# First full version of a two-layer graph-attention block with residual layernorms: weight folding, projection, four-head dense attention and score-weighted attention, as hand-synchronised engine programs

A Trainium2 kernel in raw Bass, reviewed for correctness before it was run.

## The reference

~~~python
import numpy as np
import jax
import jax.numpy as jnp
def _softmax(x, axis=-1):
    return jax.nn.softmax(x, axis=axis)
def _gelu(x):
    return jax.nn.gelu(x, approximate=True)
def _silu(x):
    return jax.nn.silu(x)
def _sigmoid(x):
    return jax.nn.sigmoid(x)
def _layernorm(x, axis=-1, eps=1e-5):
    m = jnp.mean(x, axis=axis, keepdims=True)
    v = jnp.var(x, axis=axis, keepdims=True)
    return (x - m) / jnp.sqrt(v + eps)
def _scatter_add(tgt, idx, src, axis=0):
    return tgt.at[idx].add(src)
def _segment_sum(src, seg, n):
    return jax.ops.segment_sum(src, seg, n)
kernel_name = 'mk_adj_resnorm_d2_adj_256_b71803'
def setup_inputs(seed: int = 0):
    np.random.seed(seed)
    _w = jnp.asarray
    def _rec_inputs():
        import jax
        import jax.numpy as jnp
        _gk = jax.random.key(seed)
        x = -0.000929 + 1 * jax.random.normal(jax.random.fold_in(_gk, 1), (8192, 256), jnp.float32)
        _a = jax.random.bernoulli(jax.random.fold_in(_gk, 2), 0.00195312, (8192, 8192))
        _a = jnp.logical_or(_a, jnp.swapaxes(_a, -1, -2))
        _a = jnp.logical_or(_a, jnp.eye(8192, dtype=bool))
        _af = _a.astype(jnp.float32)
        _af = _af * jax.random.uniform(jax.random.fold_in(_gk, 3), (8192, 8192), jnp.float32, 0.05, 5.41998)
        adj = _af
        return x, adj
    x, adj = _rec_inputs()
    def _L0_gnn_setup():
        import jax, jax.numpy as jnp
        import numpy as np
        N = 4096
        IN_DIM = 256
        H = 4
        D = 64
        NEG_SLOPE = 0.2
        key = jax.random.key(seed)
        k_h, k_adj, k_zero, k_W, k_a = jax.random.split(key, 5)
        h = jax.random.normal(k_h, (N, IN_DIM), dtype=jnp.float32)
        adj = jax.random.normal(k_adj, (N, N), dtype=jnp.float32)
        keep = jax.random.uniform(k_zero, (N, N)) >= 0.3
        adj_bias = jnp.where(keep, adj, 0.0)
        W = jax.random.normal(k_W, (IN_DIM, H * D), dtype=jnp.float32) * 0.05
        a = jax.random.normal(k_a, (H, 2 * D), dtype=jnp.float32) * 0.05
        return {'h': h, 'adj_bias': adj_bias, 'W': W, 'a': a}
    _L0_gnn_all = _L0_gnn_setup()
    _L0_gnn_in = {k: v for k, v in _L0_gnn_all.items() if k in ('W', 'a', )}
    del _L0_gnn_all
    def _L1_gnn_setup():
        import jax, jax.numpy as jnp
        import numpy as np
        N = 8192
        D = 256
        DENSITY = 0.02
        key = jax.random.key(seed)
        k1, k2, k3, k4 = jax.random.split(key, 4)
        inputs = jax.random.normal(k1, (N, D), dtype=jnp.float32)
        vals = jax.random.uniform(k2, (N, N), dtype=jnp.float32, minval=0.1, maxval=1.0)
        mask = jax.random.uniform(k3, (N, N), dtype=jnp.float32) < DENSITY
        adj = jnp.where(mask, vals, 0.0)
        H_v = 0.1 * jax.random.normal(k4, (D, 1), dtype=jnp.float32)
        return {'inputs': inputs, 'adj': adj, 'H_v': H_v}
    _L1_gnn_all = _L1_gnn_setup()
    _L1_gnn_in = {k: v for k, v in _L1_gnn_all.items() if k in ('H_v', )}
    del _L1_gnn_all
    return {
        "x": x,
        "adj": adj,
        "L0_gnn_W": _L0_gnn_in["W"],
        "L0_gnn_a": _L0_gnn_in["a"],
        "L1_gnn_H_v": _L1_gnn_in["H_v"],
    }
def reference(x, adj, L0_gnn_W, L0_gnn_a, L1_gnn_H_v):
    import jax
    import jax.numpy as jnp
    def _L0_gnn_ref(h, adj_bias, W, a):
        import jax, jax.numpy as jnp
        import numpy as np
        N = 4096
        IN_DIM = 256
        H = 4
        D = 64
        NEG_SLOPE = 0.2
        n = h.shape[0]
        Wh = (h @ W).reshape(n, H, D)
        a_i, a_j = (a[:, :D], a[:, D:])
        e_i = jnp.einsum('nhd,hd->nh', Wh, a_i)
        e_j = jnp.einsum('nhd,hd->nh', Wh, a_j)
        e = jax.nn.leaky_relu(e_i[:, None, :] + e_j[None, :, :], NEG_SLOPE)
        mask = (adj_bias == 0.0)[:, :, None]
        e = e + adj_bias[:, :, None]
        e = jnp.where(mask, -jnp.inf, e)
        all_masked = jnp.all(mask, axis=1, keepdims=True)
        self_loop = jnp.eye(n, dtype=bool)[:, :, None]
        e = jnp.where(all_masked & self_loop, 0.0, e)
        alpha = jax.nn.softmax(e, axis=1)
        out = jnp.einsum('ijh,jhd->ihd', alpha, Wh).reshape(n, H * D)
        return jax.nn.elu(out)
    def _L1_gnn_ref(inputs, adj, H_v):
        import jax, jax.numpy as jnp
        import numpy as np
        N = 8192
        D = 256
        DENSITY = 0.02
        scores = jnp.squeeze(inputs @ H_v, -1)
        mask = adj != 0.0
        logits = adj * scores[None, :]
        neg = jnp.asarray(jnp.finfo(logits.dtype).min, logits.dtype)
        logits = jnp.where(mask, logits, neg)
        m = jnp.max(logits, axis=1, keepdims=True)
        e = jnp.where(mask, jnp.exp(logits - m), 0.0)
        s = jnp.sum(e, axis=1, keepdims=True)
        weights = e / jnp.where(s > 0, s, 1.0)
        return weights @ inputs
    x = _layernorm(x + _L0_gnn_ref(x, adj, L0_gnn_W, L0_gnn_a), axis=-1)
    x = _layernorm(x + _L1_gnn_ref(x, adj, L1_gnn_H_v), axis=-1)
    return x
_drawn_inputs = setup_inputs
def setup_inputs(seed=0):
    import zlib
    import numpy as np
    out = dict(_drawn_inputs(seed))
    spreads = {}
    factors = {}
    for name, (base, spread) in spreads.items():
        noise = np.random.default_rng([zlib.crc32(name.encode()), seed]).standard_normal(out[name].shape)
        drawn = base * np.exp(spread * noise) if base else spread * noise
        out[name] = jnp.asarray(drawn.astype(out[name].dtype))
    for name, factor in factors.items():
        out[name] = (out[name] * factor).astype(out[name].dtype)
    return out
~~~

## The kernel

A first version; none has passed the check yet.

The kernel folds the attention vectors into the projection weights, so one matmul per row tile yields `Wh` and both score terms. It then runs dense masked softmax attention over 128-row tiles for four heads, adds the residual and normalises. A second attention layer with logits `adj * score` follows. Each softmax row block is exponentiated in place, transposed in groups of four blocks through two PSUM banks, and multiplied against values with an appended ones column, so the denominator comes out of the same accumulation. Counting semaphores, some started at one or two to stand for free buffers, order the engines inside rolled loops.

~~~python
import numpy as np
import concourse.bass as bass
from concourse import mybir
from contextlib import ExitStack
F32 = mybir.dt.float32
I32 = mybir.dt.int32
ALU = mybir.AluOpType
ACT = mybir.ActivationFunctionType
AX = mybir.AxisListType
P = 128
N = 8192
D = 256
H = 4
DH = D // H
T = N // P
HC = DH + 1
KC = D // P
EPS = 1e-5
SLOPE = 0.2
HIDDEN = -3.0e38
SEEN = -1.0e38
class Shared:
    def __init__(self, nc, ctx):
        def sb(name, shape, dt=F32):
            return ctx.enter_context(nc.sbuf_tensor(name, shape, dt))
        self.ident = sb("ident", [P, P])
        self.neg_half = sb("neg_half", [P, 1])
        self.wx = sb("wx", [P, KC, D + 2 * H])
        self.hv = sb("hv", [P, D])
        self.E = sb("E", [P, T, 2 * H])
        self.S = sb("S", [P, T])
        self.x1_dram = nc.dram_tensor("x1_dram", [N, D], F32, kind="Internal").ap()
        self.s_dram = nc.dram_tensor("s_dram", [1, N], F32, kind="Internal").ap()
        self.e_dram = nc.dram_tensor("e_dram", [H, N], F32, kind="Internal").ap()
def setup(nc, sh, W, a, hv):
    with ExitStack() as ctx:
        def sem(name):
            return ctx.enter_context(nc.semaphore(name))
        ab = ctx.enter_context(nc.sbuf_tensor("ab", [P, KC, 2 * H], F32))
        wt = ctx.enter_context(nc.sbuf_tensor("wt", [P, KC, D], F32))
        ps_t = ctx.enter_context(nc.psum_tensor("ps_wt", [P, KC, D], F32))
        ps_a = ctx.enter_context(nc.psum_tensor("ps_wa", [P, KC, 2 * H], F32))
        ab_zero, ident_zero, ident_made = sem("ab_zero"), sem("ident_zero"), sem("ident_made")
        w_loaded, a_loaded, hv_loaded = sem("w_loaded"), sem("a_loaded"), sem("hv_loaded")
        wt_made, wt_copied, wa_made, wa_copied = sem("wt_made"), sem("wt_copied"), sem("wa_made"), sem("wa_copied")
        block = ctx.enter_context(nc.Block())
        @block.sync
        def _(sp):
            for c in range(KC):
                sp.dma_start(sh.wx[:, c, 0:D], W[c * P:(c + 1) * P, :]).then_inc(w_loaded, 16)
            sp.dma_start(sh.hv[:, :], hv.rearrange("d o -> o d").to_broadcast([P, D])).then_inc(hv_loaded, 16)
            sp.wait_ge(ab_zero, 1)
            for h in range(H):
                c, p0 = h * DH // P, h * DH % P
                for side in range(2):
                    sp.dma_start(ab[p0:p0 + DH, c, side * H + h:side * H + h + 1],
                                 a[h:h + 1, side * DH:(side + 1) * DH].rearrange("o d -> d o")).then_inc(a_loaded, 16)
            sp.wait_ge(a_loaded, 16 * 2 * H)
            sp.wait_ge(w_loaded, 16 * KC)
            sp.wait_ge(hv_loaded, 16)
        @block.gpsimd
        def _(pool):
            pool.memset(ab[:, :, :], 0.0).then_inc(ab_zero, 1)
            pool.memset(sh.neg_half[:, :], -0.5)
            pool.memset(sh.ident[:, :], 0.0).then_inc(ident_zero, 1)
            pool.wait_ge(ident_zero, 1)
            pool.affine_select(out=sh.ident[:, :], in_=sh.ident[:, :], compare_op=ALU.not_equal, fill=1.0,
                               base=0, pattern=[[-1, P]], channel_multiplier=1).then_inc(ident_made, 1)
        @block.tensor
        def _(pe):
            pe.wait_ge(ident_made, 1)
            pe.wait_ge(w_loaded, 16 * KC)
            for c in range(KC):
                for b in range(KC):
                    last = pe.transpose(ps_t[:, b, c * P:(c + 1) * P], sh.wx[:, c, b * P:(b + 1) * P], sh.ident[:, :])
            last.then_inc(wt_made, 1)
            pe.wait_ge(wt_copied, 1)
            pe.wait_ge(a_loaded, 16 * 2 * H)
            for c in range(KC):
                for b in range(KC):
                    last = pe.matmul(ps_a[:, c, :], wt[:, b, c * P:(c + 1) * P], ab[:, b, :],
                                     start=(b == 0), stop=(b == KC - 1))
            last.then_inc(wa_made, 1)
        @block.vector
        def _(dve):
            dve.wait_ge(wt_made, 1)
            dve.tensor_copy(wt[:, :, :], ps_t[:, :, :]).then_inc(wt_copied, 1)
            dve.wait_ge(wa_made, 1)
            dve.tensor_copy(sh.wx[:, :, D:D + 2 * H], ps_a[:, :, :]).then_inc(wa_copied, 1)
            dve.wait_ge(wa_copied, 1)
def project(nc, sh, V, x):
    U = 8
    XB = 4
    with ExitStack() as ctx:
        def sem(name):
            return ctx.enter_context(nc.semaphore(name))
        X = ctx.enter_context(nc.sbuf_tensor("x_in", [P, 2, XB, D], F32))
        xt = ctx.enter_context(nc.sbuf_tensor("xt", [P, 2, D], F32))
        ps_x = [ctx.enter_context(nc.psum_tensor(f"ps_x{i}", [P, D], F32)) for i in range(2)]
        ps_w = [ctx.enter_context(nc.psum_tensor(f"ps_w{i}", [P, D + 2 * H], F32)) for i in range(2)]
        x_loaded = [sem(f"x_loaded{k}") for k in range(2)]
        x_used, xt_made = sem("x_used"), sem("xt_made")
        xt_copied, wh_made, wh_copied = sem("xt_copied"), sem("wh_made"), sem("wh_copied")
        block = ctx.enter_context(nc.Block())
        @block.sync
        def _(sp):
            with sp.Fori(0, T // U) as u:
                for k in range(2):
                    sp.wait_ge(x_used, u * 2 + (k + 1))
                    sp.dma_start(X[:, k, :, :],
                                 x[bass.ds((u * U + k * XB) * P, XB * P), :].rearrange("(t p) d -> p t d", p=P)
                                 ).then_inc(x_loaded[k], 16)
            for k in range(2):
                sp.wait_ge(x_loaded[k], 16 * T // U)
        @block.tensor
        def _(pe):
            pe.sem_inc(x_used, 2)
            def transpose_x(u, b):
                if b % XB == 0:
                    pe.wait_ge(x_loaded[b // XB], u * 16 + 16)
                pe.wait_ge(xt_copied, u * U + (b + 1))
                for c in range(KC):
                    last = pe.transpose(ps_x[b % 2][:, c * P:(c + 1) * P],
                                        X[:, b // XB, b % XB, c * P:(c + 1) * P], sh.ident[:, :])
                last.then_inc(xt_made, 1)
                if b % XB == XB - 1:
                    pe.drain().then_inc(x_used, 1)
            with pe.Fori(0, T // U) as u:
                transpose_x(u, 0)
                for b in range(U):
                    if b + 1 < U:
                        transpose_x(u, b + 1)
                    pe.wait_ge(xt_copied, u * U + (b + 3))
                    pe.wait_ge(wh_copied, u * U + (b + 1))
                    for c in range(KC):
                        last = pe.matmul(ps_w[b % 2][:, :], xt[:, b % 2, c * P:(c + 1) * P], sh.wx[:, c, :],
                                         start=(c == 0), stop=(c == KC - 1))
                    last.then_inc(wh_made, 1)
        @block.vector
        def _(dve):
            dve.sem_inc(xt_copied, 2)
            with dve.Fori(0, T // U) as u:
                for b in range(U):
                    dve.wait_ge(xt_made, u * U + (b + 1))
                    dve.tensor_copy(xt[:, b % 2, :], ps_x[b % 2][:, :]).then_inc(xt_copied, 1)
        @block.scalar
        def _(act):
            act.sem_inc(wh_copied, 2)
            with act.Fori(0, T // U) as u:
                for b in range(U):
                    act.wait_ge(wh_made, u * U + (b + 1))
                    act.activation(V[:, bass.ds(u * U + b, 1), :, 0:DH].squeeze(1),
                                   ps_w[b % 2][:, 0:D].rearrange("p (h d) -> p h d", h=H), ACT.Copy)
                    act.activation(sh.E[:, bass.ds(u * U + b, 1), :].squeeze(1),
                                   ps_w[b % 2][:, D:D + 2 * H], ACT.Copy).then_inc(wh_copied, 1)
GB = 4
NG = T // GB
def attend_pe(pe, sh, z, pt, ps_t, acc, n, rhs, z_made, zt_made, pt_copied, pt_used, acc_free, acc_made):
    def transpose_group(g):
        pe.wait_ge(pt_copied, n * NG + (g + 1))
        for b in range(GB):
            j = g * GB + b
            last = pe.transpose(ps_t[g % 2][:, b * P:(b + 1) * P], z[:, j * P:(j + 1) * P], sh.ident[:, :])
        last.then_inc(zt_made, 1)
    pe.wait_ge(z_made, n + 1)
    pe.wait_ge(acc_free, n + 1)
    transpose_group(0)
    for g in range(NG):
        if g + 1 < NG:
            transpose_group(g + 1)
        pe.wait_ge(pt_copied, n * NG + (g + 3))
        for b in range(GB):
            j = g * GB + b
            last = pe.matmul(acc, pt[:, g % 2, b * P:(b + 1) * P], rhs(j), start=(j == 0), stop=(j == T - 1))
        last.then_inc(pt_used, 1)
    pe.drain().then_inc(acc_made, 1)
def attend_act(act, z, neg_max, pt, ps_t, n, z_ready, z_made, zt_made, pt_copied, pt_used):
    act.wait_ge(z_ready, n + 1)
    act.activation(z[:, :], z[:, :], ACT.Exp, bias=neg_max[:, 0:1], scale=1.0).then_inc(z_made, 1)
    for g in range(NG):
        act.wait_ge(zt_made, n * NG + (g + 1))
        act.wait_ge(pt_used, n * NG + (g + 1))
        act.activation(pt[:, g % 2, :], ps_t[g % 2][:, :], ACT.Copy).then_inc(pt_copied, 1)
def layernorm_dve(dve, y, out, st, mv, var_made, rstd_made, count):
    dve.drain()
    dve.bn_stats(st[:, :], y[:, :])
    dve.drain()
    dve.bn_aggr(mv[:, :], st[:, :])
    dve.drain()
    dve.tensor_scalar_add(mv[:, 1:2], mv[:, 1:2], EPS).then_inc(var_made, 1)
    dve.wait_ge(rstd_made, count)
    return dve.tensor_scalar(out[:, :], y[:, :], mv[:, 0:1], mv[:, 1:2], ALU.subtract, ALU.mult)
def rstd_pool(pool, sh, mv, var_made, rstd_made, count):
    pool.wait_ge(var_made, count)
    pool.tensor_tensor(out=mv[:, 1:2], in0=mv[:, 1:2], in1=sh.neg_half[:, :], op=ALU.pow).then_inc(rstd_made, 1)
def general_layer0(nc, sh, V, x, adj):
    with ExitStack() as ctx:
        def sem(name):
            return ctx.enter_context(nc.semaphore(name))
        def sb(name, shape, dt=F32):
            return ctx.enter_context(nc.sbuf_tensor(name, shape, dt))
        A = sb("g0_adj", [P, N])
        z = sb("g0_z", [P, N])
        eb = sb("g0_eb", [P, N])
        xin, agg, ex, y, out1 = (sb(f"g0_{s}", [P, D]) for s in ("x", "agg", "ex", "y", "out"))
        pt = sb("g0_pt", [P, 2, GB * P])
        neg_max, m, own, r = (sb(f"g0_{s}", [P, 1]) for s in ("nm", "m", "own", "r"))
        st, mv, s1 = sb("g0_st", [P, 6]), sb("g0_mv", [P, 2]), sb("g0_s1", [P, 1])
        ps_t = [ctx.enter_context(nc.psum_tensor(f"g0_pst{i}", [P, GB * P], F32)) for i in range(2)]
        acc = ctx.enter_context(nc.psum_tensor("g0_acc", [P, HC], F32))
        e_stored, e_ready = sem("e_stored"), sem("e_ready")
        adj_loaded, x_loaded, eb_loaded = sem("g0_adj_loaded"), sem("g0_x_loaded"), sem("g0_eb_loaded")
        tile_done, eb_used = sem("g0_tile_done"), sem("g0_eb_used")
        z_ready, z_made, zt_made, pt_copied = sem("g0_z_ready"), sem("g0_z_made"), sem("g0_zt_made"), sem("g0_pt_copied")
        pt_used, acc_free, acc_made = sem("g0_pt_used"), sem("g0_acc_free"), sem("g0_acc_made")
        low_made, ex_made, var_made, rstd_made = sem("g0_low"), sem("g0_ex"), sem("g0_var"), sem("g0_rstd")
        x1_made, x1_stored, s_made, s_stored = sem("g0_x1_made"), sem("g0_x1_stored"), sem("g0_s_made"), sem("g0_s_stored")
        block = ctx.enter_context(nc.Block())
        @block.sync
        def _(sp):
            with nc.allow_non_contiguous_dma("e_j as rows, once"):
                for h in range(H):
                    sp.dma_start(sh.e_dram[h, :].rearrange("(t p) -> p t", p=P), sh.E[:, :, H + h]).then_inc(e_stored, 16)
            sp.wait_ge(e_stored, 16 * H)
            with sp.Fori(0, T) as t:
                sp.wait_ge(tile_done, t + 1)
                sp.dma_start(A[:, :], adj[bass.ds(t * P, P), :]).then_inc(adj_loaded, 16)
                sp.dma_start(xin[:, :], x[bass.ds(t * P, P), :]).then_inc(x_loaded, 16)
                for h in range(H):
                    sp.wait_ge(eb_used, t * H + (h + 1))
                    sp.dma_start(eb[:, :], sh.e_dram[h:h + 1, :].to_broadcast([P, N])).then_inc(eb_loaded, 16)
                sp.wait_ge(x1_made, t + 1)
                sp.dma_start(sh.x1_dram[bass.ds(t * P, P), :], out1[:, :]).then_inc(x1_stored, 16)
            sp.wait_ge(x1_stored, 16 * T)
            sp.wait_ge(s_made, T)
            with nc.allow_non_contiguous_dma("the scores as a row, once"):
                sp.dma_start(sh.s_dram[0, :].rearrange("(t p) -> p t", p=P), sh.S[:, :]).then_inc(s_stored, 16)
            sp.wait_ge(s_stored, 16)
        @block.vector
        def _(dve):
            dve.sem_inc(tile_done, 1)
            dve.sem_inc(eb_used, 1)
            dve.sem_inc(acc_free, 1)
            with dve.Fori(0, T) as t:
                dve.wait_ge(adj_loaded, t * 16 + 16)
                dve.tensor_scalar(z[:, :], A[:, :], 0.0, HIDDEN, ALU.is_equal, ALU.mult)
                dve.drain()
                dve.tensor_tensor(out=A[:, :], in0=A[:, :], in1=z[:, :], op=ALU.add)
                dve.drain()
                for h in range(H):
                    dve.wait_ge(eb_loaded, (t * H + h) * 16 + 16)
                    dve.tensor_scalar(z[:, :], eb[:, :], sh.E[:, bass.ds(t, 1), h:h + 1].squeeze(1), None, ALU.add).then_inc(eb_used, 1)
                    dve.drain()
                    dve.scalar_tensor_tensor(out=z[:, :], in0=z[:, :], scalar=SLOPE, in1=z[:, :],
                                             op0=ALU.mult, op1=ALU.max)
                    dve.drain()
                    dve.tensor_tensor(out=z[:, :], in0=z[:, :], in1=A[:, :], op=ALU.add)
                    dve.drain()
                    dve.reduce_max(m[:, :], z[:, :], AX.X)
                    dve.drain()
                    dve.tensor_scalar(own[:, :], m[:, :], SEEN, None, ALU.is_lt)
                    dve.tensor_scalar(neg_max[:, :], m[:, :], -1.0, None, ALU.mult).then_inc(z_ready, 1)
                    dve.wait_ge(acc_made, (t * H + h) + 1)
                    dve.reciprocal(r[:, :], acc[:, DH:HC])
                    dve.tensor_scalar(y[:, 0:DH], V[:, bass.ds(t, 1), h, 0:DH].squeeze(1), own[:, 0:1], None, ALU.mult)
                    dve.tensor_scalar(own[:, :], own[:, :], -1.0, 1.0, ALU.mult, ALU.add)
                    dve.drain()
                    dve.tensor_tensor(out=r[:, :], in0=r[:, :], in1=own[:, :], op=ALU.mult)
                    dve.drain()
                    dve.scalar_tensor_tensor(out=agg[:, h * DH:(h + 1) * DH], in0=acc[:, 0:DH], scalar=r[:, 0:1],
                                             in1=y[:, 0:DH], op0=ALU.mult, op1=ALU.add).then_inc(acc_free, 1)
                    dve.drain()
                dve.tensor_scalar(ex[:, :], agg[:, :], 0.0, None, ALU.min).then_inc(low_made, 1)
                dve.wait_ge(ex_made, t + 1)
                dve.scalar_tensor_tensor(out=y[:, :], in0=agg[:, :], scalar=0.0, in1=ex[:, :], op0=ALU.max, op1=ALU.add)
                dve.drain()
                dve.wait_ge(x_loaded, t * 16 + 16)
                dve.scalar_tensor_tensor(out=y[:, :], in0=y[:, :], scalar=-1.0, in1=xin[:, :], op0=ALU.add, op1=ALU.add).then_inc(tile_done, 1)
                layernorm_dve(dve, y, out1, st, mv, var_made, rstd_made, t + 1)
                dve.drain()
                dve.tensor_tensor_reduce(out=ex[:, :], in0=out1[:, :], in1=sh.hv[:, :], scale=1.0, scalar=0.0,
                                         op0=ALU.mult, op1=ALU.add, accum_out=s1[:, 0:1])
                dve.drain()
                dve.tensor_copy(sh.S[:, bass.ds(t, 1)], s1[:, :]).then_inc(s_made, 1)
                dve.drain().then_inc(x1_made, 1)
                dve.wait_ge(x1_stored, t * 16 + 16)
        @block.gpsimd
        def _(pool):
            with pool.Fori(0, T) as t:
                rstd_pool(pool, sh, mv, var_made, rstd_made, t + 1)
        @block.scalar
        def _(act):
            act.sem_inc(pt_copied, 2)
            with act.Fori(0, T) as t:
                for h in range(H):
                    attend_act(act, z, neg_max, pt, ps_t, t * H + h, z_ready, z_made, zt_made, pt_copied, pt_used)
                act.wait_ge(low_made, t + 1)
                act.activation(ex[:, :], ex[:, :], ACT.Exp).then_inc(ex_made, 1)
        @block.tensor
        def _(pe):
            pe.sem_inc(pt_used, 2)
            with pe.Fori(0, T) as t:
                for h in range(H):
                    attend_pe(pe, sh, z, pt, ps_t, acc[:, :], t * H + h, lambda j: V[:, j, h, :],
                              z_made, zt_made, pt_copied, pt_used, acc_free, acc_made)
def general_layer1(nc, sh, adj, out):
    CH = 2048
    with ExitStack() as ctx:
        def sem(name):
            return ctx.enter_context(nc.semaphore(name))
        def sb(name, shape, dt=F32):
            return ctx.enter_context(nc.sbuf_tensor(name, shape, dt))
        X1 = sb("g1_x1", [P, T, D + 1])
        A = sb("g1_adj", [P, N])
        z = sb("g1_z", [P, N])
        sbc = sb("g1_s", [P, N])
        hide = sb("g1_hide", [P, CH])
        y, out1 = sb("g1_y", [P, D]), sb("g1_out", [P, D])
        pt = sb("g1_pt", [P, 2, GB * P])
        neg_max, m, seen, r = (sb(f"g1_{s}", [P, 1]) for s in ("nm", "m", "seen", "r"))
        st, mv = sb("g1_st", [P, 6]), sb("g1_mv", [P, 2])
        ps_t = [ctx.enter_context(nc.psum_tensor(f"g1_pst{i}", [P, GB * P], F32)) for i in range(2)]
        acc = ctx.enter_context(nc.psum_tensor("g1_acc", [P, D + 1], F32))
        x1_loaded, s_loaded, adj_loaded, adj_used = sem("g1_x1"), sem("g1_s_loaded"), sem("g1_adj_loaded"), sem("g1_adj_used")
        ones_made = sem("g1_ones")
        z_ready, z_made, zt_made, pt_copied = sem("g1_z_ready"), sem("g1_z_made"), sem("g1_zt_made"), sem("g1_pt_copied")
        pt_used, acc_free, acc_made = sem("g1_pt_used"), sem("g1_acc_free"), sem("g1_acc_made")
        var_made, rstd_made, y_made, y_stored = sem("g1_var"), sem("g1_rstd"), sem("g1_y_made"), sem("g1_y_stored")
        block = ctx.enter_context(nc.Block())
        @block.sync
        def _(sp):
            sp.dma_start(X1[:, :, 0:D], sh.x1_dram.rearrange("(t p) d -> p t d", p=P)).then_inc(x1_loaded, 16)
            sp.dma_start(sbc[:, :], sh.s_dram[0:1, :].to_broadcast([P, N])).then_inc(s_loaded, 16)
            with sp.Fori(0, T) as t:
                sp.wait_ge(adj_used, t + 1)
                sp.dma_start(A[:, :], adj[bass.ds(t * P, P), :]).then_inc(adj_loaded, 16)
                sp.wait_ge(y_made, t + 1)
                sp.dma_start(out[bass.ds(t * P, P), :], out1[:, :]).then_inc(y_stored, 16)
            sp.wait_ge(y_stored, 16 * T)
        @block.vector
        def _(dve):
            dve.sem_inc(adj_used, 1)
            dve.sem_inc(acc_free, 1)
            dve.wait_ge(s_loaded, 16)
            dve.wait_ge(x1_loaded, 16)
            with dve.Fori(0, T) as t:
                dve.wait_ge(adj_loaded, t * 16 + 16)
                dve.tensor_tensor(out=z[:, :], in0=A[:, :], in1=sbc[:, :], op=ALU.mult)
                for c in range(N // CH):
                    cs = slice(c * CH, (c + 1) * CH)
                    dve.drain()
                    dve.tensor_scalar(hide[:, :], A[:, cs], 0.0, HIDDEN, ALU.is_equal, ALU.mult)
                    dve.drain()
                    dve.tensor_tensor(out=z[:, cs], in0=z[:, cs], in1=hide[:, :], op=ALU.add)
                dve.drain().then_inc(adj_used, 1)
                dve.reduce_max(m[:, :], z[:, :], AX.X)
                dve.drain()
                dve.tensor_scalar(seen[:, :], m[:, :], SEEN, None, ALU.is_ge)
                dve.tensor_scalar(neg_max[:, :], m[:, :], -1.0, None, ALU.mult).then_inc(z_ready, 1)
                dve.wait_ge(acc_made, t + 1)
                dve.reciprocal(r[:, :], acc[:, D:D + 1])
                dve.drain()
                dve.tensor_tensor(out=r[:, :], in0=r[:, :], in1=seen[:, :], op=ALU.mult)
                dve.drain()
                dve.scalar_tensor_tensor(out=y[:, :], in0=acc[:, 0:D], scalar=r[:, 0:1],
                                         in1=X1[:, bass.ds(t, 1), 0:D].squeeze(1), op0=ALU.mult, op1=ALU.add).then_inc(acc_free, 1)
                layernorm_dve(dve, y, out1, st, mv, var_made, rstd_made, t + 1).then_inc(y_made, 1)
                dve.wait_ge(y_stored, t * 16 + 16)
        @block.gpsimd
        def _(pool):
            pool.memset(X1[:, :, D:D + 1], 1.0).then_inc(ones_made, 1)
            with pool.Fori(0, T) as t:
                rstd_pool(pool, sh, mv, var_made, rstd_made, t + 1)
        @block.scalar
        def _(act):
            act.sem_inc(pt_copied, 2)
            with act.Fori(0, T) as t:
                attend_act(act, z, neg_max, pt, ps_t, t, z_ready, z_made, zt_made, pt_copied, pt_used)
        @block.tensor
        def _(pe):
            pe.sem_inc(pt_used, 2)
            pe.wait_ge(ones_made, 1)
            pe.wait_ge(x1_loaded, 16)
            with pe.Fori(0, T) as t:
                attend_pe(pe, sh, z, pt, ps_t, acc[:, :], t, lambda j: X1[:, j, :],
                          z_made, zt_made, pt_copied, pt_used, acc_free, acc_made)
def general(nc, sh, x, adj, out):
    with nc.sbuf_tensor("V_general", [P, T, H, HC], F32) as V:
        with nc.semaphore("ones_in_v") as ones_in_v, nc.Block() as block:
            @block.gpsimd
            def _(pool):
                pool.memset(V[:, :, :, DH:HC], 1.0).then_inc(ones_in_v, 1)
                pool.wait_ge(ones_in_v, 1)
        project(nc, sh, V, x)
        general_layer0(nc, sh, V, x, adj)
    general_layer1(nc, sh, adj, out)
def program(nc, x, adj, W, a, hv, out):
    with ExitStack() as ctx:
        sh = Shared(nc, ctx)
        setup(nc, sh, W, a, hv)
        general(nc, sh, x, adj, out)
_INS = ['x', 'adj', 'L0_gnn_W', 'L0_gnn_a', 'L1_gnn_H_v']
_OUTS = [((N, D), 'float32')]
def kernel(**inputs):
    import numpy as _np
    import concourse.bacc as _bacc
    from concourse import mybir as _mybir
    from concourse.bass_utils import run_bass_kernel_spmd as _run
    nc = _bacc.Bacc("TRN2", target_bir_lowering=False, num_devices=1)
    arrays, args = {}, []
    for name in _INS:
        a = _np.ascontiguousarray(inputs[name])
        arrays[f"in_{name}_dram"] = a
        args.append(nc.dram_tensor(f"in_{name}_dram", a.shape, _mybir.dt.from_np(a.dtype), kind="ExternalInput").ap())
    for i, (shape, dtype) in enumerate(_OUTS):
        dt = _mybir.dt.from_np(_np.dtype(dtype))
        args.append(nc.dram_tensor(f"out_{i}_dram", shape, dt, kind="ExternalOutput").ap())
    program(nc, *args)
    r = _run(nc, [arrays], core_ids=[0])
    return r.results[0]["out_0_dram"]
~~~

## The check

The check is the build for the chip, then a run in the instruction-level simulator with its race detector on. The run must end, and the outputs must be finite and agree with the reference within bounds. The ways it can end:

A. it passes
B. a data race: two accesses to the same memory (SBUF, PSUM or DRAM) that nothing orders, a PSUM bank conflict among them
C. a semaphore race: a wait that different increments can meet, or an increment or clear that is not ordered with a wait and can change what the wait sees
D. deadlock or hang: instructions wait on each other for ever, whether the build finds the cycle, the simulator stops, or the run times out
E. NaN or inf turns up in an output or on the way
F. wrong values: finite, but they differ from the reference by more than the check allows
G. a read of memory that was never written or still holds another tile's data, or an access out of bounds
H. the build refuses the kernel: no space, an operand or instruction that the hardware rules do not allow, or a check of the builder such as low-precision accumulation
I. the chip stops the program with an error

## The review, before the run

**Space.** Shared tensors take about 6 KB per partition. Layer 0 adds `V_general` 66,560, three 32 KiB rows, `pt` 4,096 and small tiles, about 180 KB in all. Layer 1 comes to about 184 KB. Both fit the roughly 208 KiB usable.

**Setup.** `wt[p,b,i] = W[i, b*P+p]`, and `ab` places head h at block h//2, partition 0 or 64. `wx[:, :, D:]` is therefore `W @ a`, with e_i in columns 0–3 and e_j in 4–7. The `ab` memset precedes its DMAs through `ab_zero`. Every shared DMA count is awaited in full.

**Projection.** For tile i, `xt_copied` starts at 2.
- The transpose waits for i+1, meaning copy i-2 is done. The matmul waits for i+3, meaning copy i is done.
- `wh_copied` at i+1 frees `ps_w[i%2]`.
- Overwriting `xt[i%2]` is gated only by `xt_made` ≥ i+1. Transpose i is issued after matmul i-2, and PE completes in order, so this holds across trips too (transpose 8 follows matmul 7).
- `x_used` starts at 2, and load (u,k) waits for 2u+k+1. Each slot has its own load semaphore, which ends at 128, matching `16 * T // U`.

**Attention pipeline.** With q = n*16+g, the `ps_t` reuse wait is q+1, the `pt` ready wait q+3 and the `pt_used` wait q+1, all consistent with starts of 2. NG is even, so buffer parity carries across heads. Transpose q+1 needs only copy q-1, so there is no cycle. Each `ps_t` fills one bank and `acc` sits in another.

**z, neg_max, acc.** The vector engine rewrites `z` and `neg_max` only after `acc_made`, which follows a PE drain. PE waits for `acc_free`, attached to the last reader of `acc`.

**DMA buffers.**
- `eb` is released by its reader through `eb_used`. `A` and `xin` are released by `tile_done`, attached to the later `xin` read.
- `out1` is protected by `dve.wait_ge(x1_stored, t * 16 + 16)`. Layer 1 does the same with `adj_used` and `y_stored`.
- Only one DMA per loop semaphore is in flight, so no partial count can satisfy a wait.
- All DRAM scratch stores are awaited before they are read.

**Same-engine order.** The Trainium skill's "VectorE: DVE Perf Modes" says a same-engine read-after-write needs a wait or similar. The vector read-after-write pairs have a `drain()` or a semaphore chain between them. One pair has neither: `y[:, 0:DH]` reads `own`, and the next instruction rewrites `own`. is write-after-read, and for this pair is likely safe.

**Numerics.** `HIDDEN` stays finite through every add, and `exp` of it is 0. The diagonal is always nonzero, so every denominator is at least 1. ELU is `max(a,0)+exp(min(a,0))-1`. Variance plus EPS is positive before `pow`. `V` and `X1` ones columns, `E`, `S` and `agg` are all written before use.

**Doubtful places.**
1. Projection PSUM: `ps_x0` and `ps_x1` are 1,024 bytes each, and `ps_w` 1,056. If separate PSUM tensors were packed rather than given a bank each, `ps_x0` and `ps_x1` would share a bank under PE and vector access, and `ps_w1` would straddle a boundary. One bank per tensor removes this. The code does not show the placement.
2. The end of `project`: no engine waits for the last two `wh_copied` increments, while the next block at once issues the DMA from `sh.E[:, :, H + h]`. Setup and the ones block end with explicit waits; this one relies on the block's closing barrier draining ScalarE.
3. Builder rules: a register-indexed pointer scalar `sh.E[:, bass.ds(t, 1), h:h+1]`, the narrow `a` loads without the non-contiguous allowance, and semaphore counts up to 4,098.
4. Semaphores released and allocated anew between phases must start at zero.

The end of `project` deserves the least trust. A barrier that drains the engines closes it, and no definite fault remains in the traced counts.

A 0.43, B 0.20, C 0.06, D 0.06, E 0.02, F 0.03, G 0.03, H 0.16, I 0.01

Forecast: A

## The result

The version passed the check.

## Why

The build, the simulator run and the race detector all accepted this version. No earlier run and no run with a part left out is shown, so the reasons below come from the code.

**Projection ring.** `dve.sem_inc(xt_copied, 2)` starts the count at two. For tile i, the transpose waits for i+1, so copies up to i-2 are done and `ps_x[i % 2]` is free. The matmul waits for i+3, so copy i is done. With i+2 it could read `xt` before its copy finished (not run). Copy i overwrites the `xt` half that matmul i-2 read. It waits for transpose i, which PE issues after that matmul.

**Input slots.** Two loads of `X` can be in flight, and each slot has its own `x_loaded[k]`. Slot k is refilled only after `pe.drain().then_inc(x_used, 1)`. The Trainium skill's "DMA: Bandwidth & Descriptors" says that two DMAs in flight on one semaphore can fill each other's counts. One semaphore for both slots would have opened that race (not run).

**Attention ring.** With q = n*NG+g, the transpose waits for `pt_copied` at q+1, the matmul waits for `pt_copied` at q+3, and ScalarE waits for `pt_used` at q+1. Both counts start at two. Had the transpose also waited for q+3, it would have needed the copy of its own output, a deadlock (not run). NG is 16, so slot parity carries over from one n to the next.

**In-place `z` and `acc`.** ScalarE exponentiates `z` after `z_ready`. VectorE writes `z` again only after `acc_made`, which sits on a PE drain behind all transposes. PE starts the next accumulation only after `acc_free`, attached to the last reader of `acc`.

**Output tile.** `dve.wait_ge(x1_stored, t * 16 + 16)` ends each trip. With it the next layernorm rewrites `out1` only after its store has finished. Layer 1 does the same with `y_stored`.

**Two groups in one tensor.** In setup, `ps_a` takes a group for c = 0 and then one for c = 1. At 64 bytes per partition it fits in one bank. The Trainium skill's "PSUM — Partial Sum Buffer" says a starting matmul clears the written bits of the whole bank but not the data. With `b` as the inner loop, group 0 is complete before group 1 starts, so its sums survive. If the tensor lies in one bank, swapping the loops would make the second matmul of group 0 overwrite its partial sum (not run).

**Numerics.** Subtracting the row maximum makes the largest term exp(0), so the denominator stays well away from zero even in a fully hidden row. `HIDDEN` remains finite through each add.

**Not settled.** The last matmul waits for 64 on `wh_copied`, which ends at 66. No semaphore wait in `project` covers ScalarE's last two tiles before `sh.E` and `V` are used. The pass fits a block end that orders the engines, but the code does not show what the block end emits. It does not show PSUM placement either. The branches for a fully masked row (`own` = 1, `seen` = 0) were not run, because every diagonal entry is nonzero.

## On a chip

A chip run is not shown. Measured `exp` errors on trn2 reach 165 ULP on inputs from 1 to 2, while the exponents here are zero or below; whether the simulator reproduces such errors is not shown. Nothing shown tells how closely GpSimd's `pow` or the fp32 matmuls on silicon match the simulated values.

## The review in hindsight

The forecast was right. The deciding step was the count work: initial values of two were set against waits of i+1 and i+3, and again against q+1 and q+3. That closed the transpose, copy and matmul rings over every trip.

The review named "The end of `project`" as the least trusted place and accepted it on the closing barrier. The pass is consistent with that, but the code alone could not prove it. PSUM placement was likewise left open, and with reason, since the code does not show it.

Real gaps remain. The review never examined the two accumulation groups in `ps_a`, which is 64 bytes per partition. Their safety depends on loop order, and `start=(b == 0)` under the outer `c` loop shows it by reading.

It also wrote "The diagonal is always nonzero, so every denominator is at least 1". The subtracted row maximum keeps the denominator safe, with or without a visible diagonal. The conclusion stands, but the reason given is not the one that protects it.

## What to carry to other kernels

For a ring of buffers driven by pre-incremented semaphores, write each wait as "copies up to i-2" or "copy i" and check it across the trip boundary. Give each DMA buffer in flight its own completion semaphore, unless the shared count is awaited in full. Where several accumulation groups share a PSUM bank, check that each group finishes before the next one's starting matmul. At the end of each phase, compare the last waited count with the final count, and find what orders the remainder.
